# A change to a kernel

A Trainium2 kernel in raw Bass. Each change is traced through the code before it is run; then its result is given, and at the end why.

## The inputs

From the reference program:

~~~python
kernel_name = 'mk_gnn_resnorm_d4_gnn_r8_d2a9d0'
~~~

The reference program's inputs, by name, type and shape:

~~~text
x: float32 [512, 512]
src: int32 [16384]
dst: int32 [16384]
edge_weight: float32 [16384]
L0_gnn_Wqkv: float32 [1536, 512]
L0_gnn_bqkv: float32 [1536]
L0_gnn_Wo: float32 [512, 512]
L0_gnn_bo: float32 [512]
L0_gnn_W1: float32 [512, 512]
L0_gnn_b1: float32 [512]
L0_gnn_g1: float32 [512]
L0_gnn_beta1: float32 [512]
L0_gnn_g2: float32 [512]
L0_gnn_beta2: float32 [512]
L1_gnn_wc: float32 [512, 512]
L1_gnn_wn: float32 [512, 512]
L1_gnn_bias: float32 [512]
L2_gnn_Wq: float32 [512, 512]
L2_gnn_bq: float32 [512]
L2_gnn_Wk: float32 [512, 512]
L2_gnn_bk: float32 [512]
L2_gnn_Wv: float32 [512, 512]
L2_gnn_bv: float32 [512]
L2_gnn_Wo: float32 [512, 512]
L2_gnn_bo: float32 [512]
L2_gnn_W1: float32 [512, 1024]
L2_gnn_b1: float32 [1024]
L2_gnn_W2: float32 [1024, 512]
L2_gnn_b2: float32 [512]
L2_gnn_g1: float32 [512]
L2_gnn_be1: float32 [512]
L2_gnn_g2: float32 [512]
L2_gnn_be2: float32 [512]
L3_gnn_W: float32 [512, 1024]
L3_gnn_b: float32 [512]
~~~

## The kernel

This version passes the check below. Parts that the changes do not touch are left out, as marked.

~~~python
import concourse.bass as bass
from concourse import mybir
from contextlib import ExitStack
FP32 = mybir.dt.float32
BF16 = mybir.dt.bfloat16
FP16 = mybir.dt.float16
I32 = mybir.dt.int32
ALU = mybir.AluOpType
ACT = mybir.ActivationFunctionType
AX = mybir.AxisListType
P = 128
N = 512
D = 512
NB = N // P
H = 8
HD = D // H
# ... lines 17 to 20 left out
NWIN = N // WIN
GI = 4
NI = NG // GI
CH = 2 * GI
CODE = 18
ROWS = CODE + 3
BIT = 16.0
PAIRS = NG // 2
EARLY = 3 * NI // 4
AHEAD = 3
NEG = -1000000000.0
EPS = 1e-05
SCALE = HD ** -0.5
R = 4
NU = 2 * NB
# ... lines 36 to 41 stand in the diff
    order = []
    def add(stage, index, engine):
        order.append(((stage,) + tuple(index), engine))
    for b in range(NB):
        add("QT", (b,), "A")
    for b in range(NB):
        add("KT", (b,), "A")
    for c, names in enumerate(beside_scatter()):
        for name in names:
            add(name[0], name[1:], "A")
        for b in range(NB):
            if c == min(b * NB + NB - 1 + AHEAD, NI - 1):
                add("V", (b,), "A")
    for b in range(NB):
        add("BD", (b,), "AD"[b % 2])
    for h in range(H):
        for b in range(NB):
            add("PT", (h, b), "AD"[b % 2])
        if 2 <= h < 2 + NB:
            add("AD", (h - 2,), "D")
    for b in range(NB):
        add("OT", (b,), "A")
    for b in range(NB):
        add("WO", (b,), "D")
    for b in range(NB + 1):
        if b < NB:
            add("HT", (b,), "A")
        if b:
            add("W1", (b - 1,), "D")
    for b in range(NB + 1):
        if b:
            add("BETA", (b - 1,), "A")
        if b < NB:
            add("X1T", (b,), "A")
        if b:
# ... lines 77 to 91 stand in the diff
    for b in range(NB // 2, NB):
        add("WO2", (b,), "D")
    for b in range(NB // 2, NB):
        add("HT2", (b,), "A")
    for f in range(2 * NB):
        add("FT", (f,), "A")
    for b in range(NB):
        add("FF", (b,), "D")
    for b in range(NB + 1):
        if b < NB:
            add("X3T", (b,), "A")
        if b:
            add("Z1", (b - 1,), "D")
    for b in range(NB):
        add("NST", (b,), "A")
    for b in range(NB):
        add("Z2", (b,), "D")
    return order
ORDER = ring_order()
POS = {name: k for k, (name, _) in enumerate(ORDER)}
EMPTIED = {}
for _k, (_name, _engine) in enumerate(ORDER):
    EMPTIED[_name] = (_engine, 1 + sum(e == _engine for _, e in ORDER[:_k]))
def ring_banks():
    claims = [name for name, _ in ORDER]
    for b in range(NB):
        claims.remove(("V", b))
        claims.insert(claims.index(beside_scatter()[b * NB + AHEAD][0]), ("V", b))
    bank_at, before, last_in, turn, held = {}, {}, {}, 0, None
    for name in claims:
        if name[0] == "S":
            turn += turn % R == held
        elif name[0] != "V":
            turn = POS[name]
        bank_at[name] = turn % R
        held = turn % R if name[0] == "V" else held if name[0] == "S" else None
        before[name] = last_in.get(turn % R)
        last_in[turn % R] = name
        turn += 1
    return bank_at, before
RING_BANK, RING_BEFORE = ring_banks()
VECTORS_0 = ["bv0", "bo0", "b10", "g10", "be10", "g20", "be20"]
VECTORS_2 = ["bv2", "bo2", "b22", "g12", "be12", "g22", "be22"]
def gnn_program(nc, a, out):
    ctx = ExitStack()
    with ctx:
        def sb(name, shape, dt=FP32):
            return ctx.enter_context(nc.sbuf_tensor(name, shape, dt))
        def sem(name):
            return ctx.enter_context(nc.semaphore(name))
        X = sb("X", [P, NB, D])
        HH = sb("HH", [P, NB, D])
        RB = sb("RB", [P, NB, D])
        QB = sb("QB", [P, NB, N])
        KB = sb("KB", [P, NB, N])
        VB = sb("VB", [P, NB, D])
        WA = sb("WA", [P, 4, NB, D])
        XT = WA[:, 3, :, :]
        WB = sb("WB", [P, NB, D])
        WC = sb("WC", [P, NB, D])
        A_SD = sb("A_SD", [P, NB, N])
# ... lines 153 to 159 stand in the diff
        sT = G[:, 0:8192].rearrange("p (s h n) -> p s h n", s=4, h=H)
        top = G[:, 8192:8448]
        sum_tree = G[:, 9216:11264].rearrange("p (s h n) -> p s h n", s=2, h=4)
        share = G[:, 11264:11520]
        NADJ = HH
        FT = WA[:, 1:3, :, :].rearrange("p w f n -> p (w f) n")
        w3 = G[:, 0:4096].rearrange("p (w k n) -> p w k n", w=2, k=NB)
        A_DS = WA[:, 0, :, :]
        B_DS = WA[:, 1, :, :]
        probsT = [XT, WA[:, 2, :, :]]
        vec = sb("vec", [P, 9, D])
        col = sb("col", [P, 6, NB])
        q0s = sb("q0s", [P, 2, NB])
# ... lines 173 to 197 left out
        later = hf[:, 768:960].rearrange("p (g c) -> p g c", c=3)
# ... lines 199 to 229 left out
        bank_all = ctx.enter_context(nc.psum_tensor("banks", [P, 4, 512], FP32))
        bank = [bank_all[:, i, :] for i in range(4)]
# ... lines 232 to 235 left out
        loads = {}
# ... lines 237 to 239 left out
        ring_full = sem("ring_full")
        act_emptied = sem("act_emptied")
        dve_emptied = sem("dve_emptied")
# ... lines 243 to 282 left out
        out_full = sem("out_full")
        head_done = sem("head_done")
        out_taken = sem("out_taken")
        stats_ready = sem("stats_ready")
        std_ready = sem("std_ready")
        h_ready = sem("h_ready")
        x_ready = sem("x_ready")
        values_ready = sem("values_ready")
        resid_ready = sem("resid_ready")
# ... lines 292 to 299 stand in the diff
        soft_sum = sem("soft_sum")
        soft_ready = sem("soft_ready")
        log_ready = sem("log_ready")
        inverse_ready = sem("inverse_ready")
        notadj_ready = sem("notadj_ready")
        out_stored = sem("out_stored")
        block = ctx.enter_context(nc.Block())
        def wait_emptied(eng, name):
            engine, count = EMPTIED[name]
            eng.wait_ge(act_emptied if engine == "A" else dve_emptied, count)
        def wait_full(eng, name):
# ... lines 311 to 316 stand in the diff
            return w.rearrange("(k p) n -> p k n", p=P)
        all_loads = ["src", "dst", "ew", "wk0", "wv0", "x", "wo0", "w10", "wcn", "bias1", "b3",
                     "col", "wqk2", "wv2", "wo2", "w12a", "w12b", "w22", "w3a", "w3b"] + VECTORS_0 + VECTORS_2
        all_loads += [f"{name}_{k}" for name in ("xT", "wq0") for k in range(NB)]
        for name in all_loads:
            load_sem(name)
        slot = {v: i for i, v in enumerate(VECTORS_0)} | {v: i for i, v in enumerate(VECTORS_2)} | \
            {"bias1": 7, "b3": 8}
        @block.sync
        def _(sp):
            def load(name, dst, src):
                sp.dma_start(dst, src).then_inc(loads[name], 16)
            def load_vector(name):
                load(name, vec[:, slot[name], :], a[name].partition_broadcast(P))
# ... lines 331 to 333 left out
            for k in range(NB):
                load(f"xT_{k}", XT[:, k, :], a["xT"][k * P:(k + 1) * P, :])
                load(f"wq0_{k}", WA[:, 0, k, :], a["wqkv0"][k * P:(k + 1) * P, 0:D])
            load("col", col[:, :, :], a["cols"].rearrange("p (g k) -> p g k", k=NB))
            load("wk0", WA[:, 1, :, :], blocks(a["wqkv0"][:, D:2 * D]))
            load("wv0", WA[:, 2, :, :], blocks(a["wqkv0"][:, 2 * D:3 * D]))
            load("bv0", vec[:, slot["bv0"], :], a["bqkv0"][2 * D:3 * D].partition_broadcast(P))
            for v in VECTORS_0[1:] + ["bias1", "b3"]:
                load_vector(v)
            sp.wait_ge(bias_built, 1)
            load("x", X[:, :, :], blocks(a["x"]))
            load("wo0", WB[:, :, :], blocks(a["wo0"]))
            load("w10", WC[:, :, :], blocks(a["w10"]))
            wait_full(sp, ("BD", NB - 1))
            load("w12b", W_SD[:, :, :], blocks(a["w12"][:, D:2 * D]))
            wait_full(sp, ("PT", H - 1, NB - 1))
# ... lines 350 to 357 stand in the diff
            load("wv2", WC[:, :, :], blocks(a["wv2"]))
# ... lines 359 to 365 stand in the diff
            load("w3b", w3[:, 1, :, :], blocks(a["w3"][D:2 * D, :]))
            for b in range(NB):
                sp.wait_ge(h_ready, 2 * NB + b + 1)
                sp.dma_start(out[b * P:(b + 1) * P, :], HH[:, b, :]).then_inc(out_stored, 16)
            sp.wait_ge(out_stored, 16 * NB)
        @block.gpsimd
        def _(pool):
            steps = [0]
# ... lines 374 to 410 left out
            for b in range(NB):
                pool.affine_select(out=W_SD[:, b, :], in_=W_SD[:, b, :], compare_op=ALU.not_equal, fill=0.0,
                                   base=b * P, pattern=[[-1, N]], channel_multiplier=1).then_inc(diag_set, 1)
# ... lines 414 to 423 left out
            with pool.Else():
                with pool.Fori(0, NWIN) as w:
                    with pool.Fori(0, NI) as i:
                        for q in range(GI):
                            base = pool.value_load(window_i[0:1, bass.ds(w, 1)], min_val=0, max_val=N - WIN)
# ... lines 429 to 431 left out
            for b in range(NB):
                wait_emptied(pool, ("V", b))
                pool.tensor_tensor(VB[:, b, :], VB[:, b, :], vec[:, slot["bv0"], :], ALU.add).then_inc(values_ready, 1)
            def resid(out_, x_, vector):
                pool.tensor_tensor(out_, x_, vec[:, slot[vector], :], ALU.add).then_inc(resid_ready, 1)
            def keep_input(w):
                flat = w.rearrange("p k n -> p (k n)")
                blocks_ = [flat[:, 0:3 * (D + P)].rearrange("p (k n) -> p k n", n=D + P)[:, :, 0:P],
                           flat[:, 3 * (D + P):4 * D].rearrange("p (k n) -> p k n", k=1)]
# ... lines 441 to 445 left out
            keep_input(WC[:, :, :])
# ... lines 447 to 450 left out
            for b in range(NB):
                resid(RB[:, b, :], X[:, b, :], "bo0")
            for b in range(NB):
                resid(QB[:, b, :], X[:, b, :], "be20")
            pool.wait_ge(loads["wcn"], 32)
            keep_input(wcn[:, 0, :, :])
            pool.wait_ge(loads["bo2"], 16)
            for b in range(NB):
                pool.wait_ge(x_ready, NB + b + 1)
                resid(RB[:, b, :], X[:, b, :], "bo2")
# ... lines 461 to 467 stand in the diff
                e, t = sT[:, u % 4, :, :], sum_tree[:, u % 2, :, :]
# ... lines 469 to 474 stand in the diff
                resid(RB[:, b, :], HH[:, b, :], "b22")
            pool.wait_ge(loads["be22"], 16)
            for b in range(NB):
                resid(VB[:, b, :], X[:, b, :], "be22")
            pool.wait_ge(loads["w3a"], 16)
            keep_input(w3[:, 0, :, :])
        @block.scalar
        def _(act):
            act.wait_ge(consts, 1)
            act.wait_ge(pads_cleared, 2)
            for code, k, value in ((code_l, CODE, 1.0), (code_l, CODE + 2, 1.0), (code_r, CODE + 1, 1.0),
                                   (code_r, CODE + 2, -CODE * BIT * BIT)):
                act.activation(code[:, :, k], ident[:, :], ACT.Copy, bias=value, scale=0.0).then_inc(code_column, 1)
            act.wait_ge(bits_ready, 1)
            act.activation(code_r[:, :, 0:CODE], bits_i[:, :, 0:CODE], ACT.Copy, bias=-BIT,
                           scale=2.0 * BIT).then_inc(code_ready, 1)
            act.wait_ge(loads["col"], 16)
            act.activation(q0s[:, 0, :], col[:, 0, :], ACT.Copy, scale=SCALE).then_inc(act_step, 1)
            act.activation(q0s[:, 1, :], col[:, 2, :], ACT.Copy, scale=SCALE).then_inc(act_step, 1)
            act.wait_ge(act_step, 2)
            def evac(name, dst, bias=None, scale=1.0, func=ACT.Identity, src=None):
                wait_full(act, name)
                src = bank_of(name)[:, :] if src is None else src(bank_of(name))
                if bias is None:
                    ins = act.activation(dst, src, ACT.Copy, scale=scale)
                else:
                    ins = act.activation(dst, src, func, bias=bias, scale=scale)
                ins.then_inc(act_emptied, 1)
            def turned(name, dst, b):
                evac(name, dst[:, :, b * P:(b + 1) * P], src=lambda t: t[:, :].rearrange("p (k n) -> p k n", k=NB))
            n_std = [0]
            def std():
                act.wait_ge(stats_ready, n_std[0] + 1)
                k = n_std[0] % STAT_SLOTS
                act.activation(sd[:, k, :], mv[:, k, 1:2], ACT.Sqrt, bias=eps[:, :]).then_inc(std_ready, 1)
                n_std[0] += 1
# ... lines 511 to 513 left out
            for r in range(4):
                act.wait_ge(codes_turned, 2 * r + 2)
                act.activation(rows_r[:, r * 1024:(r + 1) * 1024], turned_codes[1], ACT.Copy).then_inc(rows_r_ready, 1)
            for b in range(NB):
                evac(("QT", b), QB[:, b, :], bias=q0s[:, 0, b:b + 1], scale=SCALE)
            def early_hots(c):
# ... lines 520 to 522 left out
                act.activation(src_hot_of(c), src_hot_of(c), ACT.Relu, bias=1.0, scale=-1.0).then_inc(early_ready, 1)
# ... lines 524 to 528 left out
            def widen(slot_, hot_, ready, lap):
# ... lines 530 to 532 left out
                act.activation(src_wide[:, slot_, :, :, :], hot_,
                               ACT.Copy).then_inc(src_wide_ready, 1)
# ... lines 535 to 541 left out
            def take_counts(g, q):
                act.wait_ge(group_full, g + 1)
                act.wait_ge(group_added, g + 1)
                act.activation(cnt_g[:, q, :, :], group_bank[q][:, 0, :, :], ACT.Copy).then_inc(count_ready, 1)
# ... lines 546 to 570 left out
            for b in range(0, NB, 2):
                evac(("BD", b), B_DS[:, b, :])
            def exp0(h, b):
                k = h * NB + b
                act.wait_ge(row_max, k + 1)
                act.activation(probs[:, k, :], probs[:, k, :], ACT.Exp, bias=nmax[:, k:k + 1], scale=-1.0,
# ... lines 577 to 579 left out
            for h in range(H):
                for b in range(NB):
                    if h + 1 < H:
                        exp0(h + 1, b)
                    if b % 2 == 0:
                        if b == 0 and h >= 2:
                            act.wait_ge(head_done, h - 1)
                        turned(("PT", h, b), probsT[h % 2], b)
            for b in range(NB):
                turned(("OT", b), XT, b)
            std()
            std()
            for b in range(NB):
                turned(("HT", b), XT, b)
                norms_ahead(b + 1, 1)
            for _ in range(NB):
                std()
            turned(("X1T", 0), XT, 0)
            std()
            std()
            for b in range(1, NB + 1):
                evac(("BETA", b - 1), KB[:, b - 1, :])
                if b < NB:
                    turned(("X1T", b), XT, b)
                if b == 1:
                    std()
# ... lines 606 to 619 stand in the diff
            act.preload_act_table_set("natural_log_exp_and_others")
            def invert(u):
                act.wait_ge(soft_sum, u + 1)
                act.activation(sum_tree[:, u % 2, 3, :], sum_tree[:, u % 2, 0, :], ACT.Ln).then_inc(log_ready, 1)
                act.wait_ge(log_ready, u + 1)
                act.activation(sum_tree[:, u % 2, 3, :], sum_tree[:, u % 2, 3, :], ACT.Exp,
                               scale=-1.0).then_inc(inverse_ready, 1)
            def take_out(half):
                n = slice(half * UN, (half + 1) * UN)
                for i in range(2):
                    act.wait_ge(out_full, NB + 2 * half + i + 1)
                    act.activation(XT[:, 2 * i:2 * i + 2, n], bank[2 * half + i].rearrange("p (j n) -> p j n", n=UN),
                                   ACT.Copy).then_inc(out_taken, 1)
            def rectified(f, half, src):
                act.activation(FT[:, f, half * UN:(half + 1) * UN], src, ACT.Relu,
                               bias=col[:, 4 + f // NB, f % NB:f % NB + 1]).then_inc(
                                   act_emptied if half else side_evacuated, 1)
# ... lines 637 to 649 stand in the diff
            for _ in range(3):
                std()
            for b in range(NB // 2):
                act.wait_ge(side_full, 2 + b + 1)
                act.activation(XT[:, :, b * P:(b + 1) * P], bank[b].rearrange("p (k n) -> p k n", k=NB),
                               ACT.Copy).then_inc(side_evacuated, 1)
            std()
            for f in range(2 * NB):
                act.wait_ge(side_full, 4 + f + 1)
                rectified(f, 0, bank[f % 2][:, 0:UN])
            for b in range(NB // 2, NB):
                turned(("HT2", b), XT, b)
            for f in range(2 * NB):
                wait_full(act, ("FT", f))
                rectified(f, 1, bank_of(("FT", f))[:, 0:UN])
            for _ in range(2 * NB - 2):
                std()
            turned(("X3T", 0), XT, 0)
            turned(("X3T", 1), XT, 1)
            std()
            std()
            turned(("X3T", 2), XT, 2)
            turned(("X3T", 3), XT, 3)
            for b in range(NB):
                evac(("NST", b), QB[:, b, :])
            for b in range(NB):
                std()
        @block.vector
        def _(dve):
# ... lines 679 to 688 left out
            dve.tensor_reduce(mm[:, 0:1], nat[:, 1, :], AX.X, ALU.min).then_inc(tile_ranges, 1)
            dve.tensor_reduce(mm[:, 1:2], nat[:, 1, :], AX.X, ALU.max).then_inc(tile_ranges, 1)
# ... lines 691 to 696 left out
            for k in range(CODE):
                last = dve.tensor_scalar(bits_i[:, :, k].rearrange("p (t i) -> p t i", i=4),
                                         key_i.rearrange("p (i t) -> p t i", i=4), k, 1, ALU.logical_shift_right,
                                         ALU.bitwise_and)
            last.then_inc(bits_ready, 1)
# ... lines 702 to 750 left out
            def src_hots(slot_, keys):
                hot(src_hot[:, slot_, :, :, :], keys).then_inc(src_hot_ready, 1)
            def dst_hots(slot_, keys):
                hot(dst_hot[:, slot_, :, :, :], keys).then_inc(dst_hot_ready, GI)
# ... lines 755 to 759 left out
            def dst_part(c, q):
                keys = column_key[:, c * CH + 2 * q:c * CH + 2 * q + 2]
# ... lines 762 to 775 left out
            for p in range(PAIRS):
                dve.wait_ge(pair_full, p + 1)
                dve.tensor_reduce(later_of[:, 2 * (p % 2):2 * (p % 2) + 2, p // 2, :],
                                  bank_all[:, p % 2 * 2:p % 2 * 2 + 2, 0:3 * P].rearrange("p r (c e) -> p r c e", e=P),
                                  AX.X, ALU.max).then_inc(pair_taken, 1)
# ... lines 781 to 852 left out
            def row_least(h, b):
                k = h * NB + b
                dve.tensor_tensor_reduce(out=probs[:, k, :], in0=probs[:, k, :], in1=B_DS[:, b, :],
                                         scale=-1.0, scalar=3.0e38, op0=ALU.add, op1=ALU.min,
                                         accum_out=nmax[:, k:k + 1]).then_inc(row_max, 1)
            wait_emptied(dve, ("S", H - 1, NB - 1))
            for b in range(NB):
                if b % 2:
                    wait_full(dve, ("BD", b))
                    dve.tensor_copy(B_DS[:, b, :], bank_of(("BD", b))[:, :]).then_inc(dve_emptied, 1)
                wait_emptied(dve, ("BD", b))
                row_least(0, b)
            for h in range(H):
                for b in range(NB):
                    if h + 1 < H:
                        row_least(h + 1, b)
                    if b % 2:
# ... lines 870 to 872 left out
                        dve.tensor_copy(probsT[h % 2][:, :, b * P:(b + 1) * P],
                                        bank_of(("PT", h, b))[:, :].rearrange("p (k n) -> p k n", k=NB)
                                        ).then_inc(dve_emptied, 1)
                if 2 <= h < 2 + NB:
                    wait_full(dve, ("AD", h - 2))
                    dve.tensor_copy(A_DS[:, h - 2, :], bank_of(("AD", h - 2))[:, :]).then_inc(dve_emptied, 1)
                if h == H - 2:
                    dve.wait_ge(count_built, 1)
                    dve.tensor_reduce(cnt_s[:, :], A_SD[:, :, :], AX.X, ALU.add).then_inc(degree_ready, 1)
                    wait_emptied(dve, ("AD", NB - 1))
                    dve.tensor_reduce(cnt_d[:, :], A_DS[:, :, :], AX.X, ALU.add).then_inc(degree_ready, 1)
# ... lines 884 to 905 left out
            def moments(spread):
                done, k = spread
                dve.wait_ge(dve_step, done)
# ... lines 909 to 927 left out
            def take(name, dst, resid):
                wait_full(dve, name)
                dve.tensor_tensor(dst, bank_of(name)[:, :], resid, ALU.add).then_inc(dve_emptied, 1)
            def take_scaled(name, dst, scale, resid):
                wait_full(dve, name)
                dve.scalar_tensor_tensor(out=dst, in0=bank_of(name)[:, :], scalar=scale, in1=resid, op0=ALU.mult,
                                         op1=ALU.add).then_inc(dve_emptied, 1)
            def take_side(b):
                dve.wait_ge(side_full, b + 1)
                dve.tensor_tensor(HH[:, b, :], bank[b], RB[:, b, :], ALU.add).then_inc(side_taken, 1)
# ... lines 938 to 962 left out
            def double_norms_in_turn(name, resids, shifts, gain):
                for b in range(NB):
# ... lines 965 to 974 left out
                    normed(X[:, b, :], X[:, b, :], q).then_inc(x_ready, 1)
            def double_norms(name, bias, shifts, gain):
                inner, outer = [None] * NB, [None] * NB
                for b in range(NB + 2):
# ... lines 979 to 984 left out
                    if b >= 2:
                        normed(X[:, b - 2, :], X[:, b - 2, :], q).then_inc(x_ready, 1)
# ... lines 987 to 995 left out
                    if 1 <= b <= NB:
                        dve.wait_ge(resid_ready, shifts + b)
                        s = step(scaled(X[:, b - 1, :], HH[:, b - 1, :], QB[:, b - 1, :], r, c))
                    if 1 <= b <= NB:
                        dve.wait_ge(dve_step, s)
                        outer[b - 1] = moments(spread_of(X[:, b - 1, :]))
            def plain_norms(name, scales, dst, done):
                taken = [None] * NB
                for b in range(NB + 1):
# ... lines 1005 to 1011 left out
                    if b:
                        normed(dst[:, b - 1, :], HH[:, b - 1, :], r).then_inc(done, 1)
                    if b < NB:
                        taken[b] = moments(spread)
            for v in ("g10", "be10", "g20"):
                dve.wait_ge(loads[v], 16)
            affine_norms("WO", 0, "g10", vec[:, slot["be10"], :])
            dve.wait_ge(loads["b10"], 16)
            double_norms("W1", "b10", NB, "g20")
            dve.wait_ge(loads["bias1"], 16)
            for b in range(NB):
# ... lines 1023 to 1033 stand in the diff
                wait_full(dve, ("ST", u, H // 2 - 1))
                link(dve.tensor_reduce(top, ring_all[:, :, :].rearrange("p r (i n) -> p n (r i)", n=UN), AX.X,
                                       ALU.max))
                if 4 <= u < NU - 1:
                    dve.wait_ge(head_done, H - 1 + u - 3)
                if u == NU - 1:
                    dve.wait_ge(out_full, NB + 2)
                dve.tensor_tensor(sT[:, u % 4, :, :], ring_all[:, :, :].rearrange("p r (i n) -> p (r i) n", n=UN),
                                  top.rearrange("p (h n) -> p h n", h=1).broadcast_to([P, H, UN]),
                                  ALU.subtract).then_inc(dve_emptied, H // 2)
                wait_emptied(dve, ("ST", u, H // 2 - 1))
            def weigh(u):
# ... lines 1046 to 1049 left out
                dve.tensor_tensor(e, e, share.rearrange("p (h n) -> p h n", h=1).broadcast_to([P, H, UN]),
                                  ALU.mult).then_inc(soft_ready, 1)
                dve.wait_ge(soft_ready, u + 1)
            for u in range(NU):
# ... lines 1054 to 1056 left out
            dve.wait_ge(soft_exp, NU)
            e, t = sT[:, (NU - 1) % 4, :, :], sum_tree[:, (NU - 1) % 2, :, :]
            link(dve.tensor_tensor(t, e[:, 0:4, :], e[:, 4:8, :], ALU.add))
            link(dve.tensor_tensor(t[:, 0:2, :], t[:, 0:2, :], t[:, 2:4, :], ALU.add))
            dve.wait_ge(soft_sum, NU - 1)
            dve.tensor_tensor(t[:, 0, :], t[:, 0, :], t[:, 1, :], ALU.add).then_inc(soft_sum, 1)
            weigh(NU - 2)
            weigh(NU - 1)
            for v in ("g12", "be12", "g22"):
                dve.wait_ge(loads[v], 16)
            affine_norms("WO2", 2 * NB, "g12", vec[:, slot["be12"], :], 0, NB // 2, True)
            affine_norms("WO2", 2 * NB, "g12", vec[:, slot["be12"], :], NB // 2, NB)
# ... lines 1069 to 1075 left out
        def _(pe):
            def claim(name):
                if RING_BEFORE[name]:
                    wait_emptied(pe, RING_BEFORE[name])
                return bank_of(name)
            def product(name, lhs, rhs_, n_k=NB):
                t = claim(name)
                for k in range(n_k):
                    last = nc.tensor.matmul(t[:, :], lhs(k), rhs_(k), start=(k == 0), stop=(k == n_k - 1))
                last.then_inc(ring_full, 1)
            def turn(name, block_of):
                t = claim(name)
                for k in range(NB):
                    last = nc.tensor.transpose(t[:, k * P:(k + 1) * P], block_of(k), ident[:, :])
                last.then_inc(ring_full, 1)
            def cols(t, k, b):
                return t[:, k, b * P:(b + 1) * P]
# ... lines 1093 to 1095 left out
            for k in range(3):
                last = nc.tensor.transpose(bank[2][:, k * P:(k + 1) * P], nat[:, k, :], ident[:, :])
            last.then_inc(edges_turned, 1)
            pe.wait_ge(tile_ranges, 2)
            for k in range(2):
                last = nc.tensor.matmul(bank[3][0:1, k * P:(k + 1) * P], mm[:, k:k + 1], ident[:, :], start=True,
                                        stop=True)
            last.then_inc(ranges_turned, 1)
            def turn_codes(r):
                for i, (code, taken) in enumerate(((code_l, rows_l_ready), (code_r, rows_r_ready))):
# ... lines 1106 to 1108 left out
                    for t in range(8):
                        last = nc.tensor.transpose(turned_codes[i][:, t * P:(t + 1) * P], by_tile[:, r * 8 + t, :],
                                                   ident_16[:, :])
                    last.then_inc(codes_turned, 1)
            def query_part(k, b):
                t = claim(("QT", b))
                last = nc.tensor.matmul(t[:, :], cols(WA[:, 0, :, :], k, b), XT[:, k, :], start=(k == 0),
                                        stop=(k == NB - 1))
                if k == NB - 1:
                    last.then_inc(ring_full, 1)
# ... lines 1119 to 1143 left out
            def compare(p):
# ... lines 1145 to 1153 left out
                for i in range(2):
                    part = slice((p % 2 * 2 + i) * 32, (p % 2 * 2 + i + 1) * 32)
                    last = nc.tensor.matmul(bank[p % 2 * 2 + i][:, 2 * P:3 * P], rows_l[part, e + P:e + 2 * P],
                                            rows_r[part, e + P:e + 2 * P], start=True, stop=True)
                last.then_inc(pair_full, 1)
            for b in range(NB):
                t = claim(("KT", b))
                for k in range(NB):
                    last = nc.tensor.matmul(t[:, :], cols(WA[:, 1, :, :], k, b), XT[:, k, :], start=(k == 0),
                                            stop=(k == NB - 1))
                    if k == NB - 1:
                        last.then_inc(ring_full, 1)
# ... lines 1166 to 1169 left out
            def beside(c):
                for name in beside_scatter()[c]:
                    h, b = name[1:]
                    r = slice((h % 2) * HD, (h % 2 + 1) * HD)
                    nc.tensor.matmul(claim(name)[:, :], QB[r, h // 2, b * P:(b + 1) * P], KB[r, h // 2, :],
                                     start=True, stop=True).then_inc(ring_full, 1)
# ... lines 1176 to 1179 left out
            def group(g, q, slot_, hot_):
# ... lines 1181 to 1185 left out
                for j in range(2):
                    last = nc.tensor.matmul(weights, src_wide[:, slot_, q, :, j], weight_hot[:, slot_, q, :, j],
                                            start=False, stop=(j == 1), skip_group_check=True)
                last.then_inc(group_full, 1)
            def value_pass(c):
                b, k = c // NB, c % NB
                t = claim(("V", b)) if k == 0 else bank_of(("V", b))
                last = nc.tensor.matmul(t[:, :], cols(XT, k, b), WA[:, 2, k, :], start=(k == 0), stop=(k == NB - 1))
                if k == NB - 1:
                    last.then_inc(ring_full, 1)
# ... lines 1196 to 1224 left out
            for h in range(H + 1):
# ... lines 1226 to 1235 left out
                if g == 0:
                    pe.wait_ge(values_ready, NB)
                wait_emptied(pe, ("PT", g, NB - 2))
                wait_emptied(pe, ("PT", g, NB - 1))
                for b in range(NB):
                    for m in range(NB):
                        last = nc.tensor.matmul(bank[b][:, g * HD:(g + 1) * HD],
                                                probsT[g % 2][:, m, b * P:(b + 1) * P],
                                                VB[:, m, g * HD:(g + 1) * HD], start=(m == 0), stop=(m == NB - 1))
                    if g == H - 1:
                        last.then_inc(out_full, 1)
                if g < H - 1:
                    last.then_inc(head_done, 1)
            for b in range(NB):
                pe.wait_ge(out_taken, b + 1)
                turn(("OT", b), lambda k: cols(HH, b, k))
            pe.wait_ge(loads["wo0"], 16)
            for b in range(NB):
                wait_emptied(pe, ("OT", b))
                product(("WO", b), lambda k: cols(XT, k, b), lambda k: WB[:, k, :])
            pe.wait_ge(input_kept, 2)
            for b in range(NB + 1):
                if b < NB:
                    pe.wait_ge(h_ready, b + 1)
                    turn(("HT", b), lambda k: cols(HH, b, k))
                if b:
                    wait_emptied(pe, ("HT", b - 1))
                    product(("W1", b - 1), lambda k: cols(XT, k, b - 1), lambda k: WC[:, k, :])
            pe.wait_ge(loads["wcn"], 32)
            for b in range(NB + 1):
                if b:
                    wait_emptied(pe, ("X1T", b - 1))
                    product(("BETA", b - 1), lambda k: cols(XT, k, b - 1), lambda k: wcn[:, 1, k, :])
                if b < NB:
                    pe.wait_ge(x_ready, b + 1)
                    turn(("X1T", b), lambda k: cols(X, b, k))
                if b == 1:
                    pe.wait_ge(input_kept, 4)
                if b:
                    product(("ALPHA", b - 1), lambda k: cols(XT, k, b - 1), lambda k: wcn[:, 0, k, :])
# ... lines 1276 to 1316 stand in the diff
                                            VB[:, m, h * HD:(h + 1) * HD], sT[:, u % 4, UNIT_HEADS.index(h), :],
                                            start=False, stop=(m == NB - 1), skip_group_check=True)
                    if m == NB - 1 and h % 4 == 3:
                        last.then_inc(out_full, 1)
                if m < NB - 1:
                    last.then_inc(head_done, 1)
            def scores(u):
                m, n = u % NB, slice(u // NB * UN, (u // NB + 1) * UN)
                for p in range(0, H // 2, 2):
                    pair = [claim(("ST", u, p)), claim(("ST", u, p + 1))]
                    for i in range(2):
                        for j, t in enumerate(pair):
                            h = UNIT_HEADS[2 * (p + j) + i]
                            r = slice((h % 2) * HD, (h % 2 + 1) * HD)
                            last = nc.tensor.matmul(t[:, i * UN:(i + 1) * UN], KB[r, h // 2, m * P:(m + 1) * P],
                                                    QB[r, h // 2, n], start=True, stop=True)
                            if i == 1:
                                last.then_inc(ring_full, 1)
            def side_product(b):
                if b == 0:
                    pe.wait_ge(out_taken, NB + 2)
                for k in range(NB):
                    last = nc.tensor.matmul(bank[b], cols(XT, k, b), WB[:, k, :], start=(k == 0), stop=(k == NB - 1))
                last.then_inc(side_full, 1)
            def hidden(f, half, t):
                w1 = WC if f < NB else W_SD
                for k in range(NB):
# ... lines 1344 to 1362 stand in the diff
                heads_out(u)
            for b in range(NB // 2, NB):
                if b == NB // 2:
                    pe.wait_ge(out_taken, 2 * NB)
                product(("WO2", b), lambda k: cols(XT, k, b), lambda k: WB[:, k, :])
            for b in range(NB // 2):
                pe.wait_ge(side_taken, b + 1)
                pe.wait_ge(h_ready, NB + b + 1)
                for k in range(NB):
                    last = nc.tensor.transpose(bank[b][:, k * P:(k + 1) * P], cols(HH, b, k), ident[:, :])
                last.then_inc(side_full, 1)
# ... lines 1374 to 1376 left out
            for f in range(2 * NB):
                pe.wait_ge(side_evacuated, f + 1)
                hidden(f, 0, bank[f % 2][:, 0:UN])
            for b in range(NB // 2, NB):
                pe.wait_ge(h_ready, NB + b + 1)
                turn(("HT2", b), lambda k: cols(HH, b, k))
            wait_emptied(pe, ("HT2", NB - 1))
            for f in range(2 * NB):
                hidden(f, 1, claim(("FT", f))[:, 0:UN])
# ... lines 1386 to 1388 left out
            for b in range(NB):
                product(("FF", b), lambda k: cols(FT, k, b), lambda k: w22[:, k, :], n_k=2 * NB)
            pe.wait_ge(input_kept, 6)
            for b in range(NB + 1):
                if b < NB:
                    pe.wait_ge(x_ready, 2 * NB + b + 1)
                    turn(("X3T", b), lambda k: cols(X, b, k))
                if b:
                    wait_emptied(pe, ("X3T", b - 1))
                    product(("Z1", b - 1), lambda k: cols(XT, k, b - 1), lambda k: w3[:, 0, k, :])
            for b in range(NB):
                product(("NST", b), lambda k: cols(X, k, b), lambda k: A_SD[:, k, :])
# ... lines 1401 to 1404 left out
def kernel(x, src, dst, edge_weight, L0_gnn_Wqkv, L0_gnn_bqkv, L0_gnn_Wo, L0_gnn_bo, L0_gnn_W1, L0_gnn_b1,
# ... lines 1406 to 1411 left out
    def turned(w):
        return np.ascontiguousarray(np.asarray(w).T)
# ... lines 1414 to 1434 left out
~~~

## The check

Each version is built for the chip and then run in the instruction-level simulator with its race detector on. The run must end, and the outputs must be finite and agree with the reference within bounds. A version can fail by a data race, a semaphore race, a deadlock, NaN or inf, wrong values, a read of memory that it has not written, or a refusal by the build. The simulator fills memory that was never written with NaN and refuses most reads of bytes that still belong to an earlier tile. The race detector takes semaphore waits and drains, with what follows from them, as order. Queue order serves between TensorE's matmuls and transposes, except in the row-tile case below; on another engine it does not order a compute instruction's write after an earlier compute instruction's read, whatever the distance. It also counts as data races, when nothing orders them, two engines on one PSUM bank and 32-partition quadrant, reads included; two matmuls from different row tiles of one tiling mode into one bank and quadrant; and two Pool instructions in which different Q7 cores both read or both write the same 16 partitions, the cores being counted from each operand's start partition. A wait on an engine's compute instruction covers its earlier compute instructions. Most reads of SBUF or PSUM bytes last written under another tensor's name are refused, padding included.

## Change 1, to the kernel above

~~~diff
--- before.py
+++ after.py
@@ -36,6 +36,12 @@
 UN = N // 2
 STAT_SLOTS = 4
 UNIT_HEADS = [0, 2, 1, 3, 4, 6, 5, 7]
+LATER_TURNED = {1: 2, 2: 3}
+INSIDE = [[("K", 1), ("Q", 0)], [("K", 2), ("Q", 1)], [("K", 3), ("V", 0)], [("Q", 2), ("Q", 3), ("V", 1)],
+          [("V", 2)], [("V", 3)], [], []]
+INSIDE_BANK = {("K", 1): 0, ("Q", 0): 2, ("K", 2): 1, ("Q", 1): 3, ("K", 3): 0, ("V", 0): 1, ("Q", 2): 2, ("Q", 3): 3,
+               ("V", 1): 2, ("V", 2): 3, ("V", 3): 2}
+INSIDE_ORDER = [name for names in INSIDE for name in names]
 def beside_scatter():
     return [[("S", 2 * (c // NB), c % NB), ("S", 2 * (c // NB) + 1, c % NB)] for c in range(NI)]
 def ring_order():
@@ -77,15 +83,13 @@
             add("ALPHA", (b - 1,), "D")
     for b in range(NB):
         add("SUM", (b,), "D")
-    for b in range(NB + 1):
-        if b < NB:
-            add("X2T", (b,), "A")
-        if b:
-            add("V2", (b - 1,), "D")
-    for b in range(NB):
-        add("KT2", (b,), "A")
+    for b in range(NB // 2):
+        add("X2T", (b,), "A")
+    add("KT2", (0,), "A")
     for b in range(NB):
         add("QT2", (b,), "A")
+        if b in LATER_TURNED:
+            add("X2T", (LATER_TURNED[b],), "A")
     for u in range(NU):
         for p in range(H // 2):
             add("ST", (u, p), "D")
@@ -153,7 +157,7 @@
         W_SD = sb("W_SD", [P, NB, N])
         G = sb("G", [P, E_])
         probs = G[:, :].rearrange("p (k n) -> p k n", n=N)
-        wk2 = G[:, 0:2048].rearrange("p (k n) -> p k n", k=NB)
+        wk2 = WA[:, 2, :, :]
         wq2 = WA[:, 1, :, :]
         wcn = G[:, 8192:12288].rearrange("p (w k n) -> p w k n", w=2, k=NB)
         w22 = G[:, 12288:16384].rearrange("p (k n) -> p k n", k=2 * NB)
@@ -292,8 +296,8 @@
         input_kept = sem("input_kept")
         degree_ready = sem("degree_ready")
         soft_exp = sem("soft_exp")
-        query_full = sem("query_full")
-        query_taken = sem("query_taken")
+        inside_full = sem("inside_full")
+        inside_taken = sem("inside_taken")
         side_full = sem("side_full")
         side_taken = sem("side_taken")
         side_evacuated = sem("side_evacuated")
@@ -311,6 +315,8 @@
             eng.wait_ge(ring_full, POS[name] + 1)
         def bank_of(name):
             return ring[RING_BANK[name]]
+        def inside_at(name):
+            return INSIDE_ORDER.index(name) + 1
         def src_hot_at(c):
             return (early_ready, c + 1) if c < EARLY else (src_hot_ready, c + 1 - EARLY)
         def blocks(w):
@@ -350,8 +356,8 @@
             sp.dma_start(wcn[:, 1, :, :], blocks(a["wn"])).then_inc(loads["wcn"], 16)
             sp.dma_start(wcn[:, 0, :, :], blocks(a["wc"])).then_inc(loads["wcn"], 16)
             sp.dma_start(wq2, blocks(a["wq2"])).then_inc(loads["wqk2"], 16)
+            wait_full(sp, ("WO", NB - 1))
             sp.dma_start(wk2, blocks(a["wk2"])).then_inc(loads["wqk2"], 16)
-            wait_full(sp, ("WO", NB - 1))
             load("wo2", WB[:, :, :], blocks(a["wo2"]))
             load("w22", w22, a["w22"].rearrange("(k p) n -> p k n", p=P))
             wait_full(sp, ("W1", NB - 1))
@@ -359,7 +365,7 @@
             sp.wait_ge(x_ready, NB)
             for v in VECTORS_2:
                 load_vector(v)
-            wait_full(sp, ("V2", NB - 1))
+            sp.wait_ge(inside_full, inside_at(("V", NB - 1)))
             load("w12a", WC[:, :, :], blocks(a["w12"][:, 0:D]))
             sp.wait_ge(out_full, 2 * NB)
             load("w3a", w3[:, 0, :, :], blocks(a["w3"][0:D, :]))
@@ -461,7 +467,13 @@
             for b in range(NB):
                 pool.tensor_scalar(NADJ[:, b, :], A_DS[:, b, :], 0.0, 1.0 / H, ALU.is_equal,
                                    ALU.mult).then_inc(notadj_ready, 1)
+            def add_values(m):
+                pool.wait_ge(inside_taken, inside_at(("V", m)))
+                pool.tensor_tensor(VB[:, m, :], VB[:, m, :], vec[:, slot["bv2"], :], ALU.add).then_inc(values_ready, 1)
+            pool.wait_ge(loads["bv2"], 16)
             for u in range(NU - 1):
+                if 4 <= u < 6:
+                    add_values(u - 2)
                 pool.wait_ge(soft_exp, u + 1)
                 if u >= 2:
                     pool.wait_ge(soft_ready, u - 1)
@@ -469,6 +481,8 @@
                 link(pool.tensor_tensor(t, e[:, 0:4, :], e[:, 4:8, :], ALU.add))
                 link(pool.tensor_tensor(t[:, 0:2, :], t[:, 0:2, :], t[:, 2:4, :], ALU.add))
                 pool.tensor_tensor(t[:, 0, :], t[:, 0, :], t[:, 1, :], ALU.add).then_inc(soft_sum, 1)
+                if 2 <= u < 4:
+                    add_values(u - 2)
             pool.wait_ge(loads["b22"], 16)
             pool.wait_ge(h_ready, 2 * NB)
             for b in range(NB):
@@ -606,14 +620,31 @@
                     std()
             for _ in range(NB - 1):
                 std()
-            for b in range(NB):
-                turned(("X2T", b), XT, b)
-                if b == 0:
-                    std()
-            for b in range(NB):
-                evac(("KT2", b), KB[:, b, :], bias=col[:, 3, b:b + 1])
+            def take_keys(t, m, done):
+                for b in range(NB):
+                    last = act.activation(KB[:, b, m * P:(m + 1) * P], t[:, b * P:(b + 1) * P], ACT.Identity,
+                                          bias=col[:, 3, b:b + 1])
+                last.then_inc(done, 1)
+            def take_inside(name):
+                kind, i = name
+                t = bank[INSIDE_BANK[name]]
+                act.wait_ge(inside_full, inside_at(name))
+                if kind == "K":
+                    take_keys(t, i, inside_taken)
+                elif kind == "Q":
+                    act.activation(QB[:, i, UN:N], t[:, 0:UN], ACT.Identity, bias=q0s[:, 1, i:i + 1],
+                                   scale=SCALE).then_inc(inside_taken, 1)
+                else:
+                    act.activation(VB[:, i, :], t, ACT.Copy).then_inc(inside_taken, 1)
+            turned(("X2T", 0), XT, 0)
+            std()
+            turned(("X2T", 1), XT, 1)
+            wait_full(act, ("KT2", 0))
+            take_keys(bank_of(("KT2", 0)), 0, act_emptied)
             for b in range(NB):
                 evac(("QT2", b), QB[:, b, 0:UN], bias=q0s[:, 1, b:b + 1], scale=SCALE, src=lambda t: t[:, 0:UN])
+                if b in LATER_TURNED:
+                    turned(("X2T", LATER_TURNED[b]), XT, LATER_TURNED[b])
             def exp2(u):
                 wait_emptied(act, ("ST", u, H // 2 - 1))
                 act.activation(sT[:, u % 4, :, :], sT[:, u % 4, :, :], ACT.Exp).then_inc(soft_exp, 1)
@@ -637,13 +668,14 @@
             for u in range(NU):
                 if u == NU - 1:
                     take_out(0)
+                ahead = 2 if u == NB - 1 else 1
+                for name in INSIDE[u][:ahead]:
+                    take_inside(name)
                 exp2(u)
-                if u < NB:
-                    act.wait_ge(query_full, u + 1)
-                    act.activation(QB[:, u, UN:N], bank[2 + u % 2][:, 0:UN], ACT.Identity, bias=q0s[:, 1, u:u + 1],
-                                   scale=SCALE).then_inc(query_taken, 1)
                 if u:
                     invert(u - 1)
+                for name in INSIDE[u][ahead:]:
+                    take_inside(name)
             invert(NU - 1)
             act.preload_act_table_set("sqrt_and_others")
             take_out(1)
@@ -1023,11 +1055,6 @@
                 take(("ALPHA", b), RB[:, b, :], vec[:, slot["bias1"], :])
             wait_emptied(dve, ("ALPHA", NB - 1))
             plain_norms("SUM", rc[:, 0, :], X, x_ready)
-            dve.wait_ge(loads["bv2"], 16)
-            for b in range(NB):
-                wait_full(dve, ("V2", b))
-                dve.tensor_tensor(VB[:, b, :], bank_of(("V2", b))[:, :], vec[:, slot["bv2"], :],
-                                  ALU.add).then_inc(dve_emptied, 1)
             def edges_of(u):
                 return A_DS[:, u % NB, u // NB * UN:(u // NB + 1) * UN]
             def center(u):
@@ -1276,41 +1303,56 @@
             wait_emptied(pe, ("BETA", NB - 1))
             for b in range(NB):
                 product(("SUM", b), lambda k: cols(A_DS, k, b), lambda k: KB[:, k, :])
+            def turn_x2(b):
+                pe.wait_ge(x_ready, NB + b + 1)
+                turn(("X2T", b), lambda k: cols(X, b, k))
+            def keys(t, m):
+                for b in range(NB):
+                    for k in range(NB):
+                        last = nc.tensor.matmul(t[:, b * P:(b + 1) * P], cols(wk2, k, b), cols(XT, k, m),
+                                                start=(k == 0), stop=(k == NB - 1), skip_group_check=True)
+                return last
+            def queries(t, b, half):
+                for k in range(NB):
+                    last = nc.tensor.matmul(t[:, 0:UN], cols(wq2, k, b), XT[:, k, half * UN:(half + 1) * UN],
+                                            start=(k == 0), stop=(k == NB - 1))
+                return last
+            def values(t, m):
+                for k in range(NB):
+                    last = nc.tensor.matmul(t, cols(XT, k, m), WC[:, k, :], start=(k == 0), stop=(k == NB - 1))
+                return last
+            def inside(name):
+                kind, i = name
+                at = INSIDE_ORDER.index(name)
+                for earlier in INSIDE_ORDER[:at]:
+                    if INSIDE_BANK[earlier] == INSIDE_BANK[name]:
+                        pe.wait_ge(inside_taken, inside_at(earlier))
+                t = bank[INSIDE_BANK[name]]
+                last = keys(t, i) if kind == "K" else queries(t, i, 1) if kind == "Q" else values(t, i)
+                last.then_inc(inside_full, 1)
+            for b in range(NB // 2):
+                turn_x2(b)
             pe.wait_ge(loads["wqk2"], 32)
+            wait_emptied(pe, ("X2T", 0))
+            keys(claim(("KT2", 0)), 0).then_inc(ring_full, 1)
+            wait_emptied(pe, ("X2T", 1))
+            for b in range(NB):
+                queries(claim(("QT2", b)), b, 0).then_inc(ring_full, 1)
+                if b in LATER_TURNED:
+                    turn_x2(LATER_TURNED[b])
             pe.wait_ge(loads["wv2"], 16)
-            for b in range(NB + 1):
-                if b < NB:
-                    pe.wait_ge(x_ready, NB + b + 1)
-                    turn(("X2T", b), lambda k: cols(X, b, k))
-                if b:
-                    wait_emptied(pe, ("X2T", b - 1))
-                    product(("V2", b - 1), lambda k: cols(XT, k, b - 1), lambda k: WC[:, k, :])
-            for b in range(NB):
-                product(("KT2", b), lambda k: cols(wk2, k, b), lambda k: XT[:, k, :])
-            for b in range(NB):
-                t = claim(("QT2", b))
-                for k in range(NB):
-                    last = nc.tensor.matmul(t[:, 0:UN], cols(wq2, k, b), XT[:, k, 0:UN], start=(k == 0),
-                                            stop=(k == NB - 1))
-                last.then_inc(ring_full, 1)
-            def later_queries(b):
-                if b >= 2:
-                    pe.wait_ge(query_taken, b - 1)
-                for k in range(NB):
-                    last = nc.tensor.matmul(bank[2 + b % 2][:, 0:UN], cols(wq2, k, b), XT[:, k, UN:N], start=(k == 0),
-                                            stop=(k == NB - 1))
-                last.then_inc(query_full, 1)
             def out_of(j, half):
                 return bank[2 * half + j // 2][:, j % 2 * UN:(j % 2 + 1) * UN]
             def others_out(u):
                 m, half = u % NB, u // NB
-                wait_emptied(pe, ("V2", m))
+                pe.wait_ge(values_ready, NB + m + 1)
                 pe.wait_ge(notadj_ready, m + 1)
                 for j in range(H // 2):
                     nc.tensor.matmul(out_of(j, half), cols(VB, m, j), NADJ[:, m, half * UN:(half + 1) * UN],
                                      start=(m == 0 and j % 2 == 0), stop=False, skip_group_check=True)
             def heads_out(u):
                 m, half = u % NB, u // NB
+                others_out(u)
                 pe.wait_ge(soft_ready, u + 1)
                 for h in range(H):
                     last = nc.tensor.matmul(out_of(h // 2, half)[h % 2 * HD:(h % 2 + 1) * HD, :],
@@ -1344,19 +1386,24 @@
                     last = nc.tensor.matmul(t, cols(w1, k, f % NB), XT[:, k, half * UN:(half + 1) * UN], start=(k == 0),
                                             stop=(k == NB - 1))
                 last.then_inc(ring_full if half else side_full, 1)
-            wait_emptied(pe, ("KT2", NB - 1))
+            wait_emptied(pe, ("KT2", 0))
             wait_emptied(pe, ("QT2", NB - 1))
             for u in range(NU):
+                if 1 <= u < NB:
+                    pe.wait_ge(inside_taken, inside_at(("K", u)))
                 if u == NB:
-                    pe.wait_ge(query_taken, NB)
+                    pe.wait_ge(inside_taken, inside_at(("Q", NB - 1)))
                 scores(u)
-                others_out(u)
-                if u < NB:
-                    later_queries(u)
+                if u == 0:
+                    wait_emptied(pe, ("X2T", NB - 1))
                 if u == NU - 1:
                     pe.wait_ge(loads["wo2"], 16)
                     side_product(0)
-                if u >= 3:
+                for name in INSIDE[u]:
+                    if name == ("V", 1):
+                        heads_out(0)
+                    inside(name)
+                if u >= 4:
                     heads_out(u - 3)
             side_product(1)
             for u in range(NU - 3, NU):
~~~

### Trace

1. The hunks, in order.
 - Constants: adds `LATER_TURNED`, `INSIDE`, `INSIDE_BANK`, `INSIDE_ORDER`.
 - `ring_order`: the sixteen entries X2T, V2, KT2, QT2 become X2T 0 and 1, KT2 0, QT2 0 to 3, with X2T 2 and 3 interleaved.
 - `wk2` moves from `G` to `WA[:, 2]`, and its load moves after WO.
 - `inside_full` and `inside_taken` replace the query semaphores. The w12a load waits on `inside_full`.
 - Pool adds bv2 into `VB` and increments `values_ready`.
 - ScalarE takes keys, later queries and values from `bank[0..3]`.
 - VectorE loses its V2 take.
 - PE gets `keys`, `queries`, `values`, `inside`; `others_out` moves into `heads_out`, and its first call moves next to V1.

2. `wk2` in `WA[:, 2, :, :]`. The earlier users are wv0 and `probsT[1]`. The load sits behind `wait_full(sp, ("WO", NB - 1))`, and PE issues WO after every head product, which waited on `("PT", g, ...)` from both writers. FT overwrites this block only after `side_full` reaches 5, later than K3's read. PE waits `loads["wqk2"], 32`, the full total of both DMAs. No stale read is possible here.

3. Ring sequence on each engine. PE: X2T0, X2T1, KT2, QT2_0, QT2_1, X2T2, QT2_2, X2T3, QT2_3. ScalarE: the same nine in the same order. `take_keys` increments `act_emptied` once, on the last of four in-order ScalarE instructions. The counts in `EMPTIED` therefore match.

4. Ring positions. Entries before X2T: QT 4, KT 4, S 32 (`claims.index(beside_scatter()[b * NB + AHEAD][0])` reaches c = 15, and heads end at 7, so NI is 16), V 4, BD 4, PT 32, AD 4, OT 4, WO 4, HT and W1 8, BETA, X1T and ALPHA 12, SUM 4. The sum is 116, a multiple of 4. Formerly 16 entries followed, so `("ST", 0, 0)` stood at 132, bank 0. Now nine follow: X2T0 116, X2T1 117, KT2 118, QT2 119 and 120, X2T2 121, QT2_2 122, X2T3 123, QT2_3 124. `("ST", 0, 0)` is at 125.

5. Question: does anything require ST to start at bank 0? `turn = POS[name]` and `bank_at[name] = turn % R` give ST(u,0) bank 1, ST(u,1) bank 2, ST(u,2) bank 3, ST(u,3) bank 0, for every u since each unit has four entries. `scores` puts head `UNIT_HEADS[2 * (p + j) + i]` in half i of that bank. VectorE reads `ring_all[:, :, :].rearrange("p r (i n) -> p (r i) n", n=UN)`, so slot 2r+i of `sT` holds physical bank r. Formerly r equalled p, so slot s held `UNIT_HEADS[s]`. Now slot 2r+i holds p = (r-1) mod 4: slots 0 and 1 hold heads 5 and 7, slots 2 and 3 hold 0 and 2, slots 4 and 5 hold 1 and 3, slots 6 and 7 hold 4 and 6.

6. The consumer was not shifted: `sT[:, u % 4, UNIT_HEADS.index(h), :]` with `VB[:, m, h * HD:(h + 1) * HD]`. For h = 0 it reads slot 0, which is head 5's weight; for h = 1 slot 4... precisely, `UNIT_HEADS.index(1)` is 2, which holds head 0's. The max, the sum tree and `share` run over all eight slots and are indifferent to the rotation, so nothing cancels it. The definition of `ring` is in a left-out line, but it is unchanged; any fixed mapping that was right for a start of 0 mod 4 is rotated by a start of 1 mod 4. Each head's values get another head's attention weights.

7. Does an ordering fault come earlier? Claims: ST(0,0) waits X2T2, ST(0,3) at 128 waits QT2_3, ST(1,0) waits ST(0,0). VectorE waits full on ST(u,3), the last issued, so all four banks are complete. Each pair keeps even heads in one bank and odd heads in another, so row tiles do not meet in a bank.

8. `inside` banks. K1 bank 0, K2 bank 1, K3 bank 0 after K1 taken, V0 bank 1 after K2, V1 bank 2 after Q0 and Q2, V2 bank 3 after Q1 and Q3, V3 bank 2 after V1. At u = 3 `heads_out(0)` writes banks 0 and 1; its `values_ready` wait of NB+1 follows V0 taken (6), which covers K3 (5). `heads_out(4)` writes banks 2 and 3 at u = 7, after `heads_out(3)` waited `values_ready` 8, hence V3 taken. No bank conflict shows.

9. `keys` puts four sequential groups in one bank. Each start clears the whole bank's written bits, but the earlier block's group has finished and its data stay, so its sums survive.

10. Progress. ScalarE at u = 0: K1, exp, Q0. At u = 2: K3, exp, invert(1), V0. Pool adds V0 after its u = 2 sum, which needs only soft_exp 3. PE `heads_out(0)` at u = 3 comes after Q2 and Q3, which ScalarE takes before exp2(3) because `ahead` is 2 there. V1 is taken after invert(2); Pool adds it after sum 3. V2 and V3 are taken before exp2(4) and exp2(5), which Pool's u = 4 and 5 additions need. center(4) waits `head_done` 8, given by `heads_out(0)`. `take_out(0)` at u = 7 needs `heads_out(3)` from PE u = 6. No cycle shows; some VectorE lines in the unit loop are left out.

11. Data reads. K1 and Q0 read `XT` after `wait_emptied(pe, ("X2T", NB - 1))`. K1 writes KB columns 128:256 while scores(0) reads 0:128; Q writes `UN:N` while scores below u = 4 read `0:UN`. `scores(u)` waits for K u, and u = 4 for Q3. Pool touches SBUF only. w12a waits `inside_full` 11, after the last WC read.

12. Weighing. Synchronisation, banks and initialised memory close. The nine-entry ring segment rotates the ST banks by one, certain on every schedule, and mixes heads with finite, plausible weights. The remaining doubt is only whether the error stays inside the bound: non-adjacent pairs use the uniform 1/H and are unaffected, while adjacent pairs are wrong. The forecast is finite but wrong outputs.

Verdict before the run: it gives wrong values (chance of passing: 6 in 100).

### Result

The version failed with a data race.

~~~text
RaceCondition: Single-core race (core 0)
WRITE(HH) without proper synchronization with prior op READ(HH) which is PE instruction #1198, but this WRITE is only synchronized with PE instructions through #1194.
Prior Instruction I-5535 :  PE Matmult out=[dt.float32@banks_set+1792:[[2048, 128], [1, 256]]] in=[dt.float32@HH_set+256:[[2048, 128], [1, 256]], dt.float32@VB_set+384:[[2048, 128], [1, 128]]] start_tensor_calc=False stop_tensor_calc=False tile_size=(128, 128) tile_position=(0, 0) 
Current Instruction I-3387 : DVE TensorTensor wait:S[side_full]>=1 out=[dt.float32@HH_set:[[2048, 128], [1, 512]]] in=[dt.float32@banks_set:[[2048, 128], [1, 512]], dt.float32@RB_set:[[2048, 128], [1, 512]]] op=AluOpType.add  update:S[side_taken]++1
~~~

## Trying a fix

The write is `take_side(0)` into `HH[:, 0, :]`, waiting for `side_full` 1. The read, PE #1198, takes `HH_set+256` and `VB_set+384`: `NADJ[:, 0, 256:512]` and head pair j = 3, so it is the fourth matmul of `others_out(4)`. `NADJ = HH`. The hunk that moved `others_out` into `heads_out` put that call at u = 7, behind `side_product(0)`, whose last matmul the wait covers (#1194). `others_out(5)` likewise follows `side_product(1)` and reads block 1. Each side product has to follow the last reader of its block; an earlier `others_out(4)` would have to respect V3's use of bank 2. Steps 4 to 6 also hold: `("ST", 0, 0)` at 125 rotates `sT` by two slots, so the consumer has to take its slot from `RING_BANK`.

~~~diff
--- before.py
+++ after.py
@@ -1356,6 +1356,7 @@
                 pe.wait_ge(soft_ready, u + 1)
                 for h in range(H):
+                    p, i = divmod(UNIT_HEADS.index(h), 2)
                     last = nc.tensor.matmul(out_of(h // 2, half)[h % 2 * HD:(h % 2 + 1) * HD, :],
-                                            VB[:, m, h * HD:(h + 1) * HD], sT[:, u % 4, UNIT_HEADS.index(h), :],
+                                            VB[:, m, h * HD:(h + 1) * HD], sT[:, u % 4, 2 * RING_BANK[("ST", u, p)] + i, :],
                                             start=False, stop=(m == NB - 1), skip_group_check=True)
                     if m == NB - 1 and h % 4 == 3:
@@ -1397,7 +1398,4 @@
                 if u == 0:
                     wait_emptied(pe, ("X2T", NB - 1))
-                if u == NU - 1:
-                    pe.wait_ge(loads["wo2"], 16)
-                    side_product(0)
                 for name in INSIDE[u]:
                     if name == ("V", 1):
@@ -1406,7 +1404,10 @@
                 if u >= 4:
                     heads_out(u - 3)
-            side_product(1)
+            pe.wait_ge(loads["wo2"], 16)
+            side_product(0)
             for u in range(NU - 3, NU):
                 heads_out(u)
+                if u == NU - 3:
+                    side_product(1)
             for b in range(NB // 2, NB):
                 if b == NB // 2:
~~~

`side_full` 1 now follows `others_out(4)`, and `side_full` 2 follows `others_out(5)`; blocks 2 and 3 are written only after all heads. `2 * RING_BANK[("ST", u, p)] + i` gives head 0 slot 2, where its scores stand. No count changes. The added waits need weights up to unit 5, which the printed VectorE code seems to give before it takes a side product. A left-out line of that order, or another hidden fault, is the main risk. Chance of passing: 80 in 100.

The patched version passed the check.

The run confirms that the two edits together pass; each edit alone was not tested, and the patched version was not run on a chip. Moving both side products is a cure, since each `side_full` increment now follows the mask reads of its block. It orders more than the race needs: they also wait for `soft_ready` 5 and 6, which those mask reads do not need. The forecast on VectorE's order rests partly on left-out lines.

## Why change 1 failed

A semaphore increment on a PE matmul covers, of PE's own matmuls, only that one and the earlier ones. The Trainium skill's page on TensorE says that matmuls complete in program order, so a mask read is protected when it is issued ahead of the side product whose count releases the write of its block. Before the change, all eight `others_out` calls stood ahead of `side_product(0)`.

The second rule concerns the bank rotation: `sT` is filled by physical bank, so its reader has to read the slot of the scores' bank, by `RING_BANK` or by a start of `("ST", 0, 0)` at a multiple of 4. A start of `("ST", 0, 0)` at 132, a multiple of 4, had made that slot equal to `UNIT_HEADS.index(h)`.

The missing order is real on a chip. However, VectorE likely reaches `take_side(0)` only after `weigh(NU - 1)`, and PE probably finishes the read sooner. Whether a run would be harmed is unclear (not run).

The trace in hindsight. Step 1 recorded that `others_out` moves into `heads_out`, but no step tested the move against its mask operand. Step 8 placed `heads_out(4)` at u = 7 and checked only banks. Step 11 listed XT, KB, QB and WC as data reads and passed over `NADJ`. Step 10 said that Pool's u = 2 sum "needs only soft_exp 3", but the printed `pool.wait_ge(soft_ready, u - 1)` makes it wait for `soft_ready` 1 as well; this had no part in the failure. Step 12 then declared "Synchronisation, banks and initialised memory close". The line `NADJ = HH` and the place of `side_product(0)` in the unit loop were both printed, and would have shown the gap.

The bank rotation of steps 4 to 6 recounts correctly, and the patched version takes its slot from `RING_BANK`. The race detector stopped the first run before any output was compared, and no run had the race mended and the rotation left in. The forecast of wrong values is therefore supported by the code, not by a result.

To carry over. When an instruction is moved later in its engine's order, list each operand's aliases and check whether it now falls after the instruction whose semaphore lets another engine overwrite them, with no other wait that covers it.
